# A change to a kernel

A Trainium2 kernel in Tile for eight cores. Each change is traced through the code before it is run; then its result is given, and at the end why.

## The inputs

From the reference program:

~~~python
kernel_name = 'mk_conv_seq_d1_conv_nchw384_r4_a9dfc2'
~~~

The reference program's inputs, by name, type and shape, before any split over the cores:

~~~text
x: bfloat16 [32, 96, 56, 56]
L0_conv_g1: bfloat16 [96]
L0_conv_b1: bfloat16 [96]
L0_conv_w_qkv: bfloat16 [96, 288]
L0_conv_b_qkv: bfloat16 [288]
L0_conv_w_proj: bfloat16 [96, 96]
L0_conv_b_proj: bfloat16 [96]
L0_conv_g2: bfloat16 [96]
L0_conv_b2: bfloat16 [96]
L0_conv_w_fc1: bfloat16 [96, 192]
L0_conv_b_fc1: bfloat16 [192]
L0_conv_w_fc2: bfloat16 [192, 96]
L0_conv_b_fc2: bfloat16 [96]
~~~

## The kernel

This version passes the check below.

~~~python
import numpy as np
import concourse.bass as bass
import concourse.tile as tile
from concourse import mybir
from concourse.libnrt import (
    PhysicalAddress,
    get_dma_mask_from_physical,
    logical_to_physical_core_id,
)
BF = mybir.dt.bfloat16
F32 = mybir.dt.float32
I32 = mybir.dt.int32
ACT = mybir.ActivationFunctionType
ALU = mybir.AluOpType
N_IMG = 4
C = 96
T = 3136
TP = 3584
BT = 392
PRE = "L0_conv_"
def input_shard_spec():
    return {"x": (("core_a", "core_b", "hbm"), None, None, None)}
def _constants():
    eye = np.eye(128, dtype=np.float32)
    center = np.eye(96, dtype=np.float32) - 1.0 / 96.0
    onehot = np.zeros((96, 7), np.float32)
    onehot[:, 3] = 1.0
    hmask = np.zeros((96, 4), np.float32)
    for p in range(96):
        hmask[p, (p // 8) % 4] = 1.0
    mj = np.zeros((96, 3, 64), np.float32)
    mi = np.zeros((96, 3, 4, 49), np.float32)
    reg = np.zeros((3, 49), np.int64)
    for r in range(7):
        for c in range(7):
            reg[0, r * 7 + c] = int(c >= 4)
            reg[1, r * 7 + c] = int(r >= 4)
            reg[2, r * 7 + c] = 2 * int(r >= 4) + int(c >= 4)
    for g in range(3):
        for t in range(3):
            for k in range(4):
                ind = (reg[t] == k).astype(np.float32)
                if not ind.any():
                    continue
                mj[32 * g + k, t, :49] = -100.0 * (1.0 - ind)
                mi[32 * g + k, t, :, :] = ind[None, :]
    return eye, center, onehot, hmask, mj.reshape(96, -1), mi.reshape(96, -1)
def kernel(tc, ins, outs):
    nc = tc.nc
    x_in = ins["x"]
    out = outs[0]
    P = lambda k: ins[PRE + k]
    stage = nc.dram_tensor("stage_in", [7, N_IMG, 2, C, T // 2], BF)
    from contextlib import ExitStack
    with ExitStack() as es:
        es.enter_context(nc.allow_low_precision(reason="bf16 activations"))
        const = es.enter_context(tc.tile_pool(name="const", bufs=1))
        sb = es.enter_context(tc.tile_pool(name="sb", bufs=2))
        dr = es.enter_context(tc.tile_pool(name="dr", bufs=2, space=bass.MemoryType.DRAM))
        psS = es.enter_context(tc.tile_pool(name="psS", bufs=2, space=bass.MemoryType.PSUM))
        psM = es.enter_context(tc.tile_pool(name="psM", bufs=4, space=bass.MemoryType.PSUM))
        def mm_psum(parts=128, cols=512, dt=F32):
            return psM.tile([parts, cols], dt, name="mm", tag="mm")
        xn = []
        for n in range(N_IMG):
            t = sb.tile([C, 56, 56], BF, name="xn")
            nc.sync.dma_start(out=t[:, 0:53, :], in_=x_in[n, :, 3:56, :])
            nc.sync.dma_start(out=t[:, 53:56, :], in_=x_in[n, :, 0:3, :])
            xn.append(t)
        eye, center, onehot, hmask, mj, mi = _constants()
        def const_load(name, arr, dt):
            src = nc.inline_tensor(arr, name=name + "_src")
            t = const.tile(list(arr.shape), dt, name=name)
            nc.gpsimd.dma_start(t[:], src[:])
            return t
        identb = const_load("identb", eye, BF)
        centf = const_load("centf", center, F32)
        oneh = const_load("oneh", onehot, BF)
        hm = const_load("hm", hmask, F32)
        mjt = const_load("mjt", mj, BF)
        mit = const_load("mit", mi, BF)
        def col_load(key, lo, hi):
            t16 = const.tile([hi - lo, 1], BF, name=f"{key}{lo}_h")
            nc.scalar.dma_start(out=t16[:], in_=P(key)[lo:hi].rearrange("(c o) -> c o", o=1))
            t = const.tile([hi - lo, 1], F32, name=f"{key}{lo}_f")
            nc.vector.tensor_copy(out=t[:], in_=t16[:])
            return t16, t
        wqkv_b = const.tile([C, 288], BF, name="wqkv_b")
        nc.scalar.dma_start(out=wqkv_b[:], in_=P("w_qkv")[:, :])
        wp = const.tile([C, C], BF, name="wp")
        nc.scalar.dma_start(out=wp[:], in_=P("w_proj")[:, :])
        w1_b = const.tile([C, 192], BF, name="w1_b")
        nc.scalar.dma_start(out=w1_b[:], in_=P("w_fc1")[:, :])
        w2a = const.tile([128, C], BF, name="w2a")
        nc.scalar.dma_start(out=w2a[:], in_=P("w_fc2")[0:128, :])
        w2b = const.tile([128, 2, C], BF, name="w2b")
        nc.vector.memset(w2b[:], 0.0)
        nc.scalar.dma_start(out=w2b[0:64, 0, :], in_=P("w_fc2")[128:192, :])
        nc.scalar.dma_start(out=w2b[64:128, 1, :], in_=P("w_fc2")[128:192, :])
        g1h, g1 = col_load("g1", 0, 96)
        b1h, b1 = col_load("b1", 0, 96)
        g2h, g2 = col_load("g2", 0, 96)
        b2h, b2 = col_load("b2", 0, 96)
        _, bq = col_load("b_qkv", 0, 96)
        _, bk = col_load("b_qkv", 96, 192)
        _, bv = col_load("b_qkv", 192, 288)
        _, bp = col_load("b_proj", 0, 96)
        _, bf1a = col_load("b_fc1", 0, 128)
        bf1b16 = const.tile([128, 1], BF, name="bf1b16")
        for h in range(2):
            nc.scalar.dma_start(out=bf1b16[64 * h:64 * h + 64, :],
                                in_=P("b_fc1")[128:192].rearrange("(c o) -> c o", o=1))
        _, bf2 = col_load("b_fc2", 0, 96)
        epsc = const.tile([128, 1], F32, name="epsc")
        nc.vector.memset(epsc[:], 1e-5)
        wgf = const.tile([C, 288], F32, name="wgf")
        nc.vector.tensor_scalar(out=wgf[:], in0=wqkv_b[:], scalar1=g1[:], scalar2=None, op0=ALU.mult)
        ps = mm_psum()
        nc.tensor.matmul(ps[0:96, 0:288], lhsT=centf[:], rhs=wgf[:], start=True, stop=True)
        wq = const.tile([C, 96], BF, name="wq")
        nc.vector.tensor_scalar(out=wq[:], in0=ps[0:96, 0:96], scalar1=8 ** -0.5, scalar2=None, op0=ALU.mult)
        wkv = const.tile([C, 192], BF, name="wkv")
        nc.vector.tensor_copy(out=wkv[:], in_=ps[0:96, 96:288])
        w1f = const.tile([C, 192], F32, name="w1f")
        nc.vector.tensor_scalar(out=w1f[:], in0=w1_b[:], scalar1=g2[:], scalar2=None, op0=ALU.mult)
        ps = mm_psum()
        nc.tensor.matmul(ps[0:96, 0:192], lhsT=centf[:], rhs=w1f[:], start=True, stop=True)
        w1 = const.tile([C, 192], BF, name="w1")
        nc.vector.tensor_copy(out=w1[:], in_=ps[0:96, 0:192])
        ps = mm_psum()
        for i in range(3):
            nc.tensor.matmul(ps[0:96, 2 * i:2 * i + 1], lhsT=wqkv_b[:, 96 * i:96 * i + 96], rhs=b1h[:],
                             start=True, stop=True)
        nc.tensor.matmul(ps[0:128, 8:9], lhsT=w1_b[:, 0:128], rhs=b2h[:], start=True, stop=True)
        nc.tensor.matmul(ps[0:64, 10:11], lhsT=w1_b[:, 128:192], rhs=b2h[:], start=True, stop=True)
        nc.tensor.matmul(ps[64:128, 10:11], lhsT=w1_b[:, 128:192], rhs=b2h[:], start=True, stop=True)
        qb = const.tile([C, 1], F32, name="qb")
        nc.vector.tensor_scalar(out=qb[:], in0=ps[0:96, 0:1], scalar1=bq[:], scalar2=8 ** -0.5,
                                op0=ALU.add, op1=ALU.mult)
        kb = const.tile([C, 1], F32, name="kb")
        nc.vector.tensor_scalar(out=kb[:], in0=ps[0:96, 2:3], scalar1=bk[:], scalar2=None, op0=ALU.add)
        vb = const.tile([C, 1], F32, name="vb")
        nc.vector.tensor_scalar(out=vb[:], in0=ps[0:96, 4:5], scalar1=bv[:], scalar2=None, op0=ALU.add)
        fb1a = const.tile([128, 1], F32, name="fb1a")
        nc.vector.tensor_scalar(out=fb1a[:], in0=ps[:, 8:9], scalar1=bf1a[:], scalar2=None, op0=ALU.add)
        fb1b = const.tile([128, 1], F32, name="fb1b")
        nc.vector.tensor_tensor(out=fb1b[:], in0=ps[:, 10:11], in1=bf1b16[:], op=ALU.add)
        wpf = const.tile([C, C], F32, name="wpf")
        nc.vector.tensor_copy(out=wpf[:], in_=wp[:])
        ps = mm_psum()
        nc.tensor.matmul(ps[0:96, 0:1], lhsT=wpf[:], rhs=vb[:], start=True, stop=True)
        pb = const.tile([C, 1], F32, name="pb")
        nc.vector.tensor_scalar(out=pb[:], in0=ps[0:96, 0:1], scalar1=bp[:], scalar2=None, op0=ALU.add)
        NB = 3
        kpads, vbds, pts = [], [], []
        for i in range(NB):
            t = const.tile([C, 8, 64], BF, name=f"kpad{i}")
            nc.gpsimd.memset(t[:], 0.0)
            kpads.append(t)
            t = const.tile([128, 4, 2, 12, 9], BF, name=f"vbd{i}")
            nc.gpsimd.memset(t[:], 0.0)
            nc.gpsimd.memset(t[0:49, :, 0, :, 8:9], 1.0)
            nc.gpsimd.memset(t[64:113, :, 1, :, 8:9], 1.0)
            vbds.append(t)
        NPT = 6
        for i in range(NPT):
            t = const.tile([128, 4 * 196 + 16], BF, name=f"pt{i}")
            nc.gpsimd.memset(t[:, 784:800], 1.0)
            pts.append(t)
        def padded(name, num, cols):
            ts = []
            for i in range(num):
                t = const.tile([C, cols], BF, name=f"{name}{i}")
                nc.gpsimd.memset(t[:, T:cols], 0.0)
                ts.append(t)
            return ts
        xss = padded("xs", 2, T + 16)
        xwp = padded("xw", 3, TP)
        fp = padded("f", 2, TP)
        xs2s = [const.tile([C, T], BF, name=f"xs2_{i}") for i in range(2)]
        qbds = []
        for i in range(2):
            t = const.tile([C, 4, T], BF, name=f"qbd{i}")
            (nc.vector if i == 0 else nc.gpsimd).memset(t[:], 0.0)
            qbds.append(t)
        ones = const.tile([C, 1], BF, name="ones")
        nc.vector.memset(ones[:], 1.0)
        def layernorm(src, dst):
            x2 = sb.tile([C, TP], BF, name="x2")
            nc.vector.tensor_tensor(out=x2[:], in0=src[:], in1=src[:], op=ALU.mult)
            st = mm_psum()
            for part, s in enumerate((src, x2)):
                v = s[:].rearrange("p (a c) -> p c a", c=28)
                for c in range(28):
                    k = part * 28 + c
                    nc.tensor.matmul(st[:, k:k + 1], lhsT=v[:, c, :], rhs=ones[:], start=True, stop=True)
            ms = sb.tile([128, 56], F32, name="ms")
            nc.vector.tensor_scalar(out=ms[:], in0=st[:, 0:56], scalar1=1.0 / 96, scalar2=None, op0=ALU.mult)
            var = sb.tile([128, 28], F32, name="var")
            sq = sb.tile([128, 28], F32, name="sq")
            y = sb.tile([128, 28], F32, name="y")
            nc.vector.tensor_tensor(out=sq[:], in0=ms[:, 0:28], in1=ms[:, 0:28], op=ALU.mult)
            nc.vector.tensor_tensor(out=var[:], in0=ms[:, 28:56], in1=sq[:], op=ALU.subtract)
            nc.vector.tensor_scalar(out=var[:], in0=var[:], scalar1=0.0, scalar2=1e-5, op0=ALU.max, op1=ALU.add)
            nc.vector.tensor_scalar(out=y[:].bitcast(I32), in0=var[:].bitcast(I32), scalar1=1, scalar2=None,
                                    op0=ALU.logical_shift_right)
            nc.vector.tensor_scalar(out=y[:].bitcast(I32), in0=y[:].bitcast(I32), scalar1=-1.0,
                                    scalar2=float(0x5F3759DF), op0=ALU.mult, op1=ALU.add)
            r = sb.tile([128, 28], BF, name="rr")
            for it in range(3):
                nc.vector.tensor_tensor(out=sq[:], in0=y[:], in1=y[:], op=ALU.mult)
                nc.vector.scalar_tensor_tensor(out=sq[:], in0=sq[:], scalar=-0.5, in1=var[:], op0=ALU.mult,
                                               op1=ALU.mult)
                nc.vector.scalar_tensor_tensor(out=(r if it == 2 else y)[:], in0=sq[:], scalar=1.5, in1=y[:],
                                               op0=ALU.add, op1=ALU.mult)
            rd = dr.tile([112, 28], BF, name="rd")
            nc.sync.dma_start(out=rd[:], in_=r[0:112, :])
            rb = sb.tile([C, T], BF, name="rb")
            nc.sync.dma_start(out=rb[:], in_=rd[:].rearrange("a b -> (a b)").partition_broadcast(C))
            yield
            for h in range(2):
                hs = slice(h * 1568, h * 1568 + 1568)
                nc.vector.tensor_tensor(out=dst[:, hs], in0=src[:, hs], in1=rb[:, hs], op=ALU.mult)
                yield
        def permute(n):
            xw = xwp[n % 3]
            d = xw[:, 0:T].rearrange("p (wr wc r c) -> p wr wc r c", wr=8, wc=8, r=7)
            s = xn[n][:].rearrange("p (wr r) c -> p wr r c", r=7)
            for wr in range(8):
                o_ = d[:, wr, 0:7].rearrange("p w r c -> p r w c")
                i_ = s[:, wr, :, 3:52].rearrange("p r (w c) -> p r w c", c=7)
                if n == 0 and wr % 2:
                    nc.vector.tensor_copy(out=o_, in_=i_)
                else:
                    nc.gpsimd.tensor_copy(out=o_, in_=i_)
                if wr % 2:
                    yield
            nc.gpsimd.tensor_copy(out=d[:, :, 7, :, 0:4], in_=s[:, :, :, 52:56])
            nc.gpsimd.tensor_copy(out=d[:, :, 7, :, 4:7], in_=s[:, :, :, 0:3])
            yield
        cnt = {"b": 0, "pt": 0}
        def qproj(n, xs):
            qt = sb.tile([C, T], BF, name="qt")
            for b in range(8):
                ps = mm_psum()
                nc.tensor.matmul(ps[0:96, 0:BT], lhsT=wq[:], rhs=xs[:, b * BT:b * BT + BT], start=True, stop=True)
                nc.vector.tensor_scalar(out=qt[:, b * BT:(b + 1) * BT], in0=ps[0:96, 0:BT], scalar1=qb[:],
                                        scalar2=None, op0=ALU.add)
                if b % 4 == 3:
                    hs = slice((b - 3) * BT, (b + 1) * BT)
                    for r in range(4):
                        for g in range(3):
                            rows = slice(32 * g + 8 * r, 32 * g + 8 * r + 8)
                            nc.sync.dma_start(out=qbds[n % 2][rows, r, hs], in_=qt[rows, hs])
                    yield
        def band(n, wr):
            xw, xs, f, qbd = xwp[n % 3], xss[n % 2], fp[n % 2], qbds[n % 2]
            t0 = wr * BT
            kp = kpads[cnt["b"] % NB]
            vbd = vbds[cnt["b"] % NB]
            cnt["b"] += 1
            ps = mm_psum()
            nc.tensor.matmul(ps[0:96, 0:BT], lhsT=wkv[:, 0:96], rhs=xs[:, t0:t0 + BT], start=True, stop=True)
            nc.vector.tensor_copy(out=kp[:, :, 0:49], in_=ps[0:96, 0:BT].rearrange("p (w j) -> p w j", j=49))
            ps = mm_psum()
            wins = [[(dp * 4 + y), (dp * 4 + 2 + y)] for dp in range(2) for y in range(2)]
            for pr in range(4):
                for w in range(2):
                    win = wins[pr][w]
                    nc.tensor.matmul(ps[64 * w:64 * w + 64, 96 * pr:96 * pr + 96],
                                     lhsT=xs[:, t0 + win * 49:t0 + win * 49 + 64], rhs=wkv[:, 96:192],
                                     start=True, stop=True)
            for w in range(2):
                s = slice(64 * w, 64 * w + 49)
                (nc.vector.tensor_copy if w else nc.scalar.copy)(out=vbd[s, :, w, :, 0:8],
                                      in_=ps[s, 0:384].rearrange("p (a h d) -> p a h d", a=4, h=12))
            ptg = []
            for g in range(3):
                S = psS.tile([128, 2, 512], F32, name="S")
                gs = slice(32 * g, 32 * g + 32)
                for pr in range(4):
                    for w in range(2):
                        win = wins[pr][w]
                        o = S[64 * w:64 * w + 64, pr // 2, (pr % 2) * 196:(pr % 2) * 196 + 196]
                        mt = (1 if wr == 7 else -1) if win < 7 else (2 if wr == 7 else 0)
                        nc.tensor.matmul(o, lhsT=kp[gs, win, :],
                                         rhs=qbd[gs, :, t0 + win * 49:t0 + win * 49 + 49],
                                         start=True, stop=(mt < 0))
                        if mt >= 0:
                            nc.tensor.matmul(o, lhsT=mjt[gs, mt * 64:mt * 64 + 64],
                                             rhs=mit[gs, mt * 196:mt * 196 + 196], start=False, stop=True)
                pt = pts[cnt["pt"] % NPT]
                cnt["pt"] += 1
                nc.scalar.activation(out=pt[:, 0:784].rearrange("p (a c) -> p a c", a=2), in_=S[:, :, 0:392],
                                     func=ACT.Exp)
                ptg.append(pt)
            ps = mm_psum()
            ov = ps[:, 0:432].rearrange("p (a w h e) -> p a w h e", a=2, w=2, h=12)
            for dp in range(2):
                for h in range(12):
                    for y in range(2):
                        pr = dp * 2 + y
                        c0 = pr * 196 + (h % 4) * 49
                        nc.tensor.matmul(ov[64 * y:64 * y + 64, dp, :, h, :],
                                         lhsT=ptg[h // 4][:, c0:c0 + 64], rhs=vbd[:, pr, :, h, :],
                                         start=True, stop=True)
            rs = sb.tile([128, 48], F32, name="rs", bufs=3)
            o2 = ps[:, 0:432].rearrange("p (b e) -> p b e", e=9)
            nc.vector.reciprocal(out=rs[:].rearrange("p (b o) -> p b o", o=1), in_=o2[:, :, 8:9])
            on = sb.tile([128, 4, 96], BF, name="on", bufs=3)
            nc.vector.tensor_tensor(out=on[:].rearrange("p a (h d) -> p (a h) d", d=8), in0=o2[:, :, 0:8],
                                    in1=rs[:].rearrange("p (b o) -> p b o", o=1).to_broadcast([128, 48, 8]),
                                    op=ALU.mult)
            pt_ = mm_psum(128, 512, BF)
            for a in range(4):
                nc.tensor.transpose(pt_[0:96, 128 * a:128 * a + 128], on[:, a, :], identb[:])
            ot = sb.tile([C, BT], BF, name="ot", bufs=3)
            nc.scalar.copy(out=ot[:].rearrange("p (w i) -> p w i", i=49),
                                  in_=pt_[0:96, :].rearrange("p (w i) -> p w i", i=64)[:, :, 0:49])
            ps = mm_psum()
            nc.tensor.matmul(ps[0:96, 0:BT], lhsT=wp[:], rhs=ot[:], start=True, stop=True)
            nc.vector.scalar_tensor_tensor(out=f[:, t0:t0 + BT], in0=ps[0:96, 0:BT], scalar=pb[:],
                                           in1=xw[:, t0:t0 + BT], op0=ALU.add, op1=ALU.add)
        def ln2(n):
            yield from layernorm(fp[n % 2], xs2s[n % 2])
        def mlp(n):
            f, xs2 = fp[n % 2], xs2s[n % 2]
            for half in range(2):
                ow = sb.tile([C, 28, 56], BF, name="ow")
                for bp2 in range(2):
                    t0 = half * 1568 + bp2 * 784
                    hb = mm_psum()
                    h1s = []
                    for k in range(2):
                        ha = mm_psum()
                        nc.tensor.matmul(ha[:, 0:BT], lhsT=w1[:, 0:128], rhs=xs2[:, t0 + k * BT:t0 + k * BT + BT],
                                         start=True, stop=True)
                        nc.tensor.matmul(hb[64 * k:64 * k + 64, 0:BT], lhsT=w1[:, 128:192],
                                         rhs=xs2[:, t0 + k * BT:t0 + k * BT + BT], start=True, stop=True)
                        h1 = sb.tile([128, BT], BF, name="h1", bufs=4)
                        nc.scalar.activation(out=h1[:], in_=ha[:, 0:BT], func=ACT.Gelu, bias=fb1a[:])
                        h1s.append(h1)
                    h2 = sb.tile([128, BT], BF, name="h2", bufs=2)
                    nc.scalar.activation(out=h2[:], in_=hb[:, 0:BT], func=ACT.Gelu, bias=fb1b[:])
                    for k in range(2):
                        tt = t0 + k * BT
                        ps = mm_psum()
                        nc.tensor.matmul(ps[0:96, 0:BT], lhsT=w2a[:], rhs=h1s[k][:], start=True, stop=False)
                        nc.tensor.matmul(ps[0:96, 0:BT], lhsT=w2b[:, k, :], rhs=h2[:], start=False, stop=True)
                        o = sb.tile([C, BT], BF, name="o", bufs=3)
                        nc.vector.scalar_tensor_tensor(out=o[:], in0=ps[0:96, 0:BT], scalar=bf2[:],
                                                       in1=f[:, tt:tt + BT], op0=ALU.add, op1=ALU.add)
                        lr = (bp2 * 2 + k) * 7
                        d = ow[:, lr:lr + 7, :]
                        s = o[:].rearrange("p (w r c) -> p r w c", w=8, r=7)
                        nc.gpsimd.tensor_copy(out=d[:, :, 3:52].rearrange("p r (w c) -> p r w c", c=7),
                                              in_=s[:, :, 0:7, :])
                        nc.gpsimd.tensor_copy(out=d[:, :, 52:56], in_=s[:, :, 7, 0:4])
                        nc.gpsimd.tensor_copy(out=d[:, :, 0:3], in_=s[:, :, 7, 4:7])
                yield n, half, ow
        groups = [list(range(8))]
        tcc = es.enter_context(tc.collective(replica_groups=groups, shared_outs=[stage[:]], sems=2 * N_IMG))
        def rows_out(imgs, half):
            if half == 0:
                return [((0, 28), (3, 31))]
            return [((0, 25), (31, 56)), ((25, 28), (0, 3))]
        def emit_out(n, half, ow):
            ch = n * 2 + half
            if ow is not None:
                for (a0, a1), (i0, i1) in rows_out(n, half):
                    nc.sync.dma_start(out=out[n, :, i0:i1, :], in_=ow[:, a0:a1, :])
            for arm in tc.SwitchCoreId([mybir.EngineType.Pool, mybir.EngineType.SP], n=256):
                rank = arm.logical % 8
                base = arm.logical - rank
                phys = [logical_to_physical_core_id(base + r, arm.node_id_4) for r in range(8)]
                pa = PhysicalAddress.from_phys(phys[0], node_id=arm.node_id_4)
                if rank:
                    if ow is not None:
                        tcc.remote_dma(stage[rank - 1, n, half], ow[:].rearrange("p a b -> p (a b)"),
                                       remote_sem=tcc.sems[ch], pid=pa.pnc, routing_id=pa.rid,
                                       dma_engine_mask=get_dma_mask_from_physical(phys[rank], phys[0]))
                elif ch > 0:
                    if ch == 1:
                        tcc.wait_entry_barrier(synchronizes=[stage[:]])
                    pn, ph = divmod(ch - 1, 2)
                    inc = sum(bin(get_dma_mask_from_physical(phys[r], phys[0])).count("1") for r in range(1, 8))
                    tcc.wait_inc(tcc.sems[ch - 1], inc, acquire=[stage[:, pn, ph]])
                    for (a0, a1), (i0, i1) in rows_out(pn, ph):
                        dst = out[:, :, i0:i1, :].rearrange("(r m) c a b -> m c r (a b)", m=4)[pn, :, 1:8, :]
                        src = stage[:, pn, ph, :, a0 * 56:a1 * 56].rearrange("r c t -> c r t")
                        nc.sync.dma_start(out=dst, in_=src)
        def prep(n):
            yield from permute(n)
            yield from layernorm(xwp[n % 3], xss[n % 2])
            yield from qproj(n, xss[n % 2])
        def drain(g):
            for _ in g:
                pass
        def step(g, k=1):
            for _ in range(k):
                next(g, None)
        with tc.manual_schedule(engines={mybir.EngineType.Activation}):
            drain(prep(0))
            for n in range(N_IMG + 1):
                nxt = prep(n + 1) if n + 1 < N_IMG else iter(())
                l2 = ln2(n - 1) if n else iter(())
                for b in range(8):
                    if n < N_IMG:
                        band(n, b)
                    if b == 0:
                        step(l2)
                    if b == 2:
                        drain(l2)
                    if b == 3 and n:
                        for item in mlp(n - 1):
                            emit_out(*item)
                    step(nxt, 2)
                drain(nxt)
            emit_out(N_IMG, 0, None)
~~~

## The check

Each version is built for the chip and then run in the instruction-level simulator with its race detector on. The run must end, and the outputs must be finite and agree with the reference within bounds. A version can fail by a data race, a semaphore race, a deadlock, NaN or inf, wrong values, a read of memory that it has not written, or a refusal by the build. The simulator fills memory that was never written with NaN and refuses most reads of bytes that still belong to an earlier tile. Tile gives a tile its slot at its first write; tiles of one tag take their slots in the order in which the code first writes them, while other ready work may be reordered; a deadlock over slots is found when the kernel is built.

## Change 1, to the kernel above

~~~diff
--- before.py
+++ after.py
@@ -185,42 +185,53 @@
             qbds.append(t)
         ones = const.tile([C, 1], BF, name="ones")
         nc.vector.memset(ones[:], 1.0)
-        def layernorm(src, dst):
-            x2 = sb.tile([C, TP], BF, name="x2")
-            nc.vector.tensor_tensor(out=x2[:], in0=src[:], in1=src[:], op=ALU.mult)
+        def layernorm(src, dst, halves):
+            h0, nc_ = halves[0], 14 * len(halves)
+            c0 = h0 * 1568
+            ntok = 112 * nc_
+            w = 128 * nc_
+            x2 = sb.tile([C, TP], BF, name="x2", bufs=2)
+            for k in range(len(halves)):
+                q = slice(c0 + k * (w // len(halves)), c0 + (k + 1) * (w // len(halves)))
+                o = slice(q.start - c0, q.stop - c0)
+                nc.vector.tensor_tensor(out=x2[:, o], in0=src[:, q], in1=src[:, q], op=ALU.mult)
+                yield
             st = mm_psum()
-            for part, s in enumerate((src, x2)):
-                v = s[:].rearrange("p (a c) -> p c a", c=28)
-                for c in range(28):
-                    k = part * 28 + c
+            for part, sv in enumerate((src[:, c0:c0 + w], x2[:, 0:w])):
+                v = sv.rearrange("p (a c) -> p c a", c=nc_)
+                for c in range(nc_):
+                    k = part * nc_ + c
                     nc.tensor.matmul(st[:, k:k + 1], lhsT=v[:, c, :], rhs=ones[:], start=True, stop=True)
             ms = sb.tile([128, 56], F32, name="ms")
-            nc.vector.tensor_scalar(out=ms[:], in0=st[:, 0:56], scalar1=1.0 / 96, scalar2=None, op0=ALU.mult)
-            var = sb.tile([128, 28], F32, name="var")
-            sq = sb.tile([128, 28], F32, name="sq")
-            y = sb.tile([128, 28], F32, name="y")
-            nc.vector.tensor_tensor(out=sq[:], in0=ms[:, 0:28], in1=ms[:, 0:28], op=ALU.mult)
-            nc.vector.tensor_tensor(out=var[:], in0=ms[:, 28:56], in1=sq[:], op=ALU.subtract)
-            nc.vector.tensor_scalar(out=var[:], in0=var[:], scalar1=0.0, scalar2=1e-5, op0=ALU.max, op1=ALU.add)
-            nc.vector.tensor_scalar(out=y[:].bitcast(I32), in0=var[:].bitcast(I32), scalar1=1, scalar2=None,
+            nc.vector.tensor_scalar(out=ms[:, 0:2 * nc_], in0=st[:, 0:2 * nc_], scalar1=1.0 / 96, scalar2=None,
+                                    op0=ALU.mult)
+            yield
+            var = sb.tile([128, 28], F32, name="var")[:, 0:nc_]
+            sq = sb.tile([128, 28], F32, name="sq")[:, 0:nc_]
+            y = sb.tile([128, 28], F32, name="y")[:, 0:nc_]
+            r = sb.tile([128, 28], BF, name="rr")[:, 0:nc_]
+            nc.vector.tensor_tensor(out=sq, in0=ms[:, 0:nc_], in1=ms[:, 0:nc_], op=ALU.mult)
+            nc.vector.tensor_tensor(out=var, in0=ms[:, nc_:2 * nc_], in1=sq, op=ALU.subtract)
+            nc.vector.tensor_scalar(out=var, in0=var, scalar1=0.0, scalar2=1e-5, op0=ALU.max, op1=ALU.add)
+            nc.vector.tensor_scalar(out=y.bitcast(I32), in0=var.bitcast(I32), scalar1=1, scalar2=None,
                                     op0=ALU.logical_shift_right)
-            nc.vector.tensor_scalar(out=y[:].bitcast(I32), in0=y[:].bitcast(I32), scalar1=-1.0,
+            nc.vector.tensor_scalar(out=y.bitcast(I32), in0=y.bitcast(I32), scalar1=-1.0,
                                     scalar2=float(0x5F3759DF), op0=ALU.mult, op1=ALU.add)
-            r = sb.tile([128, 28], BF, name="rr")
             for it in range(3):
-                nc.vector.tensor_tensor(out=sq[:], in0=y[:], in1=y[:], op=ALU.mult)
-                nc.vector.scalar_tensor_tensor(out=sq[:], in0=sq[:], scalar=-0.5, in1=var[:], op0=ALU.mult,
-                                               op1=ALU.mult)
-                nc.vector.scalar_tensor_tensor(out=(r if it == 2 else y)[:], in0=sq[:], scalar=1.5, in1=y[:],
+                nc.vector.tensor_tensor(out=sq, in0=y, in1=y, op=ALU.mult)
+                nc.vector.scalar_tensor_tensor(out=sq, in0=sq, scalar=-0.5, in1=var, op0=ALU.mult, op1=ALU.mult)
+                nc.vector.scalar_tensor_tensor(out=r if it == 2 else y, in0=sq, scalar=1.5, in1=y,
                                                op0=ALU.add, op1=ALU.mult)
-            rd = dr.tile([112, 28], BF, name="rd")
-            nc.sync.dma_start(out=rd[:], in_=r[0:112, :])
+            rd = dr.tile([112, 28], BF, name="rd")[:, 0:nc_]
+            nc.sync.dma_start(out=rd, in_=r[0:112])
             rb = sb.tile([C, T], BF, name="rb")
-            nc.sync.dma_start(out=rb[:], in_=rd[:].rearrange("a b -> (a b)").partition_broadcast(C))
-            yield
-            for h in range(2):
-                hs = slice(h * 1568, h * 1568 + 1568)
-                nc.vector.tensor_tensor(out=dst[:, hs], in0=src[:, hs], in1=rb[:, hs], op=ALU.mult)
+            nc.sync.dma_start(out=rb[:, 0:ntok], in_=rd.unsqueeze(0).to_broadcast([C, 112, nc_]))
+            yield
+            yield
+            for k in range(len(halves)):
+                o = slice(k * 1568, k * 1568 + 1568)
+                q = slice(c0 + k * 1568, c0 + k * 1568 + 1568)
+                nc.vector.tensor_tensor(out=dst[:, q], in0=src[:, q], in1=rb[:, o], op=ALU.mult)
                 yield
         def permute(n):
             xw = xwp[n % 3]
@@ -240,124 +251,139 @@
             yield
         cnt = {"b": 0, "pt": 0}
         def qproj(n, xs):
-            qt = sb.tile([C, T], BF, name="qt")
+            qt = sb.tile([C, T], BF, name="qt", bufs=1)
             for b in range(8):
                 ps = mm_psum()
                 nc.tensor.matmul(ps[0:96, 0:BT], lhsT=wq[:], rhs=xs[:, b * BT:b * BT + BT], start=True, stop=True)
-                nc.vector.tensor_scalar(out=qt[:, b * BT:(b + 1) * BT], in0=ps[0:96, 0:BT], scalar1=qb[:],
-                                        scalar2=None, op0=ALU.add)
+                nc.scalar.activation(out=qt[:, b * BT:(b + 1) * BT], in_=ps[0:96, 0:BT], func=ACT.Identity,
+                                     bias=qb[:])
                 if b % 4 == 3:
                     hs = slice((b - 3) * BT, (b + 1) * BT)
                     for r in range(4):
                         for g in range(3):
                             rows = slice(32 * g + 8 * r, 32 * g + 8 * r + 8)
                             nc.sync.dma_start(out=qbds[n % 2][rows, r, hs], in_=qt[rows, hs])
-                    yield
-        def band(n, wr):
-            xw, xs, f, qbd = xwp[n % 3], xss[n % 2], fp[n % 2], qbds[n % 2]
-            t0 = wr * BT
-            kp = kpads[cnt["b"] % NB]
-            vbd = vbds[cnt["b"] % NB]
-            cnt["b"] += 1
+                yield
+        WINS = [[(dp * 4 + y), (dp * 4 + 2 + y)] for dp in range(2) for y in range(2)]
+        kps, vs, ops, ons, ots, ptg = {}, {}, {}, {}, {}, {}
+        def kv(i):
+            n, wr = divmod(i, 8)
+            xs, t0 = xss[n % 2], wr * BT
+            kp, vbd = kpads[i % NB], vbds[i % NB]
             ps = mm_psum()
             nc.tensor.matmul(ps[0:96, 0:BT], lhsT=wkv[:, 0:96], rhs=xs[:, t0:t0 + BT], start=True, stop=True)
             nc.vector.tensor_copy(out=kp[:, :, 0:49], in_=ps[0:96, 0:BT].rearrange("p (w j) -> p w j", j=49))
             ps = mm_psum()
-            wins = [[(dp * 4 + y), (dp * 4 + 2 + y)] for dp in range(2) for y in range(2)]
             for pr in range(4):
                 for w in range(2):
-                    win = wins[pr][w]
+                    win = WINS[pr][w]
                     nc.tensor.matmul(ps[64 * w:64 * w + 64, 96 * pr:96 * pr + 96],
                                      lhsT=xs[:, t0 + win * 49:t0 + win * 49 + 64], rhs=wkv[:, 96:192],
                                      start=True, stop=True)
             for w in range(2):
                 s = slice(64 * w, 64 * w + 49)
-                (nc.vector.tensor_copy if w else nc.scalar.copy)(out=vbd[s, :, w, :, 0:8],
-                                      in_=ps[s, 0:384].rearrange("p (a h d) -> p a h d", a=4, h=12))
-            ptg = []
-            for g in range(3):
-                S = psS.tile([128, 2, 512], F32, name="S")
-                gs = slice(32 * g, 32 * g + 32)
-                for pr in range(4):
-                    for w in range(2):
-                        win = wins[pr][w]
-                        o = S[64 * w:64 * w + 64, pr // 2, (pr % 2) * 196:(pr % 2) * 196 + 196]
-                        mt = (1 if wr == 7 else -1) if win < 7 else (2 if wr == 7 else 0)
-                        nc.tensor.matmul(o, lhsT=kp[gs, win, :],
-                                         rhs=qbd[gs, :, t0 + win * 49:t0 + win * 49 + 49],
-                                         start=True, stop=(mt < 0))
-                        if mt >= 0:
-                            nc.tensor.matmul(o, lhsT=mjt[gs, mt * 64:mt * 64 + 64],
-                                             rhs=mit[gs, mt * 196:mt * 196 + 196], start=False, stop=True)
-                pt = pts[cnt["pt"] % NPT]
-                cnt["pt"] += 1
-                nc.scalar.activation(out=pt[:, 0:784].rearrange("p (a c) -> p a c", a=2), in_=S[:, :, 0:392],
-                                     func=ACT.Exp)
-                ptg.append(pt)
-            ps = mm_psum()
-            ov = ps[:, 0:432].rearrange("p (a w h e) -> p a w h e", a=2, w=2, h=12)
+                (nc.vector.tensor_copy if w else nc.scalar.copy)(
+                    out=vbd[s, :, w, :, 0:8], in_=ps[s, 0:384].rearrange("p (a h d) -> p a h d", a=4, h=12))
+        def scores(i, g):
+            n, wr = divmod(i, 8)
+            qbd, t0, kp = qbds[n % 2], wr * BT, kpads[i % NB]
+            S = psS.tile([128, 2, 512], F32, name="S")
+            gs = slice(32 * g, 32 * g + 32)
+            for pr in range(4):
+                for w in range(2):
+                    win = WINS[pr][w]
+                    o = S[64 * w:64 * w + 64, pr // 2, (pr % 2) * 196:(pr % 2) * 196 + 196]
+                    mt = (1 if wr == 7 else -1) if win < 7 else (2 if wr == 7 else 0)
+                    nc.tensor.matmul(o, lhsT=kp[gs, win, :], rhs=qbd[gs, :, t0 + win * 49:t0 + win * 49 + 49],
+                                     start=True, stop=(mt < 0))
+                    if mt >= 0:
+                        nc.tensor.matmul(o, lhsT=mjt[gs, mt * 64:mt * 64 + 64],
+                                         rhs=mit[gs, mt * 196:mt * 196 + 196], start=False, stop=True)
+            pt = pts[(3 * i + g) % NPT]
+            nc.scalar.activation(out=pt[:, 0:784].rearrange("p (a c) -> p a c", a=2), in_=S[:, :, 0:392],
+                                 func=ACT.Exp)
+            ptg[i, g] = pt
+        def pv(i, g):
+            if g == 0:
+                ops[i] = mm_psum()
+            ov = ops[i][:, 0:432].rearrange("p (a w h e) -> p a w h e", a=2, w=2, h=12)
             for dp in range(2):
-                for h in range(12):
+                for h in range(4 * g, 4 * g + 4):
                     for y in range(2):
                         pr = dp * 2 + y
                         c0 = pr * 196 + (h % 4) * 49
-                        nc.tensor.matmul(ov[64 * y:64 * y + 64, dp, :, h, :],
-                                         lhsT=ptg[h // 4][:, c0:c0 + 64], rhs=vbd[:, pr, :, h, :],
-                                         start=True, stop=True)
+                        nc.tensor.matmul(ov[64 * y:64 * y + 64, dp, :, h, :], lhsT=ptg[i, g][:, c0:c0 + 64],
+                                         rhs=vbds[i % NB][:, pr, :, h, :], start=True, stop=True)
+        def norm(i):
+            o2 = ops.pop(i)[:, 0:432].rearrange("p (b e) -> p b e", e=9)
             rs = sb.tile([128, 48], F32, name="rs", bufs=3)
-            o2 = ps[:, 0:432].rearrange("p (b e) -> p b e", e=9)
             nc.vector.reciprocal(out=rs[:].rearrange("p (b o) -> p b o", o=1), in_=o2[:, :, 8:9])
             on = sb.tile([128, 4, 96], BF, name="on", bufs=3)
             nc.vector.tensor_tensor(out=on[:].rearrange("p a (h d) -> p (a h) d", d=8), in0=o2[:, :, 0:8],
                                     in1=rs[:].rearrange("p (b o) -> p b o", o=1).to_broadcast([128, 48, 8]),
                                     op=ALU.mult)
+            ons[i] = on
+        def transp(i):
             pt_ = mm_psum(128, 512, BF)
+            on = ons.pop(i)
             for a in range(4):
                 nc.tensor.transpose(pt_[0:96, 128 * a:128 * a + 128], on[:, a, :], identb[:])
             ot = sb.tile([C, BT], BF, name="ot", bufs=3)
             nc.scalar.copy(out=ot[:].rearrange("p (w i) -> p w i", i=49),
-                                  in_=pt_[0:96, :].rearrange("p (w i) -> p w i", i=64)[:, :, 0:49])
+                           in_=pt_[0:96, :].rearrange("p (w i) -> p w i", i=64)[:, :, 0:49])
+            ots[i] = ot
+        def proj(i):
+            n, wr = divmod(i, 8)
+            t0 = wr * BT
             ps = mm_psum()
-            nc.tensor.matmul(ps[0:96, 0:BT], lhsT=wp[:], rhs=ot[:], start=True, stop=True)
-            nc.vector.scalar_tensor_tensor(out=f[:, t0:t0 + BT], in0=ps[0:96, 0:BT], scalar=pb[:],
-                                           in1=xw[:, t0:t0 + BT], op0=ALU.add, op1=ALU.add)
-        def ln2(n):
-            yield from layernorm(fp[n % 2], xs2s[n % 2])
-        def mlp(n):
+            nc.tensor.matmul(ps[0:96, 0:BT], lhsT=wp[:], rhs=ots.pop(i)[:], start=True, stop=True)
+            nc.vector.scalar_tensor_tensor(out=fp[n % 2][:, t0:t0 + BT], in0=ps[0:96, 0:BT], scalar=pb[:],
+                                           in1=xwp[n % 3][:, t0:t0 + BT], op0=ALU.add, op1=ALU.add)
+        def ln2(n, half):
+            yield from layernorm(fp[n % 2], xs2s[n % 2], [half])
+        def mlp(n, half):
             f, xs2 = fp[n % 2], xs2s[n % 2]
-            for half in range(2):
-                ow = sb.tile([C, 28, 56], BF, name="ow")
-                for bp2 in range(2):
-                    t0 = half * 1568 + bp2 * 784
-                    hb = mm_psum()
-                    h1s = []
-                    for k in range(2):
-                        ha = mm_psum()
-                        nc.tensor.matmul(ha[:, 0:BT], lhsT=w1[:, 0:128], rhs=xs2[:, t0 + k * BT:t0 + k * BT + BT],
-                                         start=True, stop=True)
-                        nc.tensor.matmul(hb[64 * k:64 * k + 64, 0:BT], lhsT=w1[:, 128:192],
-                                         rhs=xs2[:, t0 + k * BT:t0 + k * BT + BT], start=True, stop=True)
-                        h1 = sb.tile([128, BT], BF, name="h1", bufs=4)
-                        nc.scalar.activation(out=h1[:], in_=ha[:, 0:BT], func=ACT.Gelu, bias=fb1a[:])
-                        h1s.append(h1)
-                    h2 = sb.tile([128, BT], BF, name="h2", bufs=2)
-                    nc.scalar.activation(out=h2[:], in_=hb[:, 0:BT], func=ACT.Gelu, bias=fb1b[:])
-                    for k in range(2):
-                        tt = t0 + k * BT
-                        ps = mm_psum()
-                        nc.tensor.matmul(ps[0:96, 0:BT], lhsT=w2a[:], rhs=h1s[k][:], start=True, stop=False)
-                        nc.tensor.matmul(ps[0:96, 0:BT], lhsT=w2b[:, k, :], rhs=h2[:], start=False, stop=True)
-                        o = sb.tile([C, BT], BF, name="o", bufs=3)
-                        nc.vector.scalar_tensor_tensor(out=o[:], in0=ps[0:96, 0:BT], scalar=bf2[:],
-                                                       in1=f[:, tt:tt + BT], op0=ALU.add, op1=ALU.add)
-                        lr = (bp2 * 2 + k) * 7
-                        d = ow[:, lr:lr + 7, :]
-                        s = o[:].rearrange("p (w r c) -> p r w c", w=8, r=7)
-                        nc.gpsimd.tensor_copy(out=d[:, :, 3:52].rearrange("p r (w c) -> p r w c", c=7),
-                                              in_=s[:, :, 0:7, :])
-                        nc.gpsimd.tensor_copy(out=d[:, :, 52:56], in_=s[:, :, 7, 0:4])
-                        nc.gpsimd.tensor_copy(out=d[:, :, 0:3], in_=s[:, :, 7, 4:7])
-                yield n, half, ow
+            ow = sb.tile([C, 28, 56], BF, name="ow")
+            h1s, h2s = {}, {}
+            def up(bp2):
+                t0 = half * 1568 + bp2 * 784
+                hb = mm_psum()
+                for k in range(2):
+                    ha = mm_psum()
+                    nc.tensor.matmul(ha[:, 0:BT], lhsT=w1[:, 0:128], rhs=xs2[:, t0 + k * BT:t0 + k * BT + BT],
+                                     start=True, stop=True)
+                    nc.tensor.matmul(hb[64 * k:64 * k + 64, 0:BT], lhsT=w1[:, 128:192],
+                                     rhs=xs2[:, t0 + k * BT:t0 + k * BT + BT], start=True, stop=True)
+                    h1 = sb.tile([128, BT], BF, name="h1", bufs=4)
+                    nc.scalar.activation(out=h1[:], in_=ha[:, 0:BT], func=ACT.Gelu, bias=fb1a[:])
+                    h1s[bp2, k] = h1
+                h2 = sb.tile([128, BT], BF, name="h2", bufs=2)
+                nc.scalar.activation(out=h2[:], in_=hb[:, 0:BT], func=ACT.Gelu, bias=fb1b[:])
+                h2s[bp2] = h2
+            def down(bp2):
+                for k in range(2):
+                    tt = half * 1568 + bp2 * 784 + k * BT
+                    ps = mm_psum()
+                    nc.tensor.matmul(ps[0:96, 0:BT], lhsT=w2a[:], rhs=h1s[bp2, k][:], start=True, stop=False)
+                    nc.tensor.matmul(ps[0:96, 0:BT], lhsT=w2b[:, k, :], rhs=h2s[bp2][:], start=False, stop=True)
+                    o = sb.tile([C, BT], BF, name="o", bufs=3)
+                    nc.vector.scalar_tensor_tensor(out=o[:], in0=ps[0:96, 0:BT], scalar=bf2[:],
+                                                   in1=f[:, tt:tt + BT], op0=ALU.add, op1=ALU.add)
+                    lr = (bp2 * 2 + k) * 7
+                    d = ow[:, lr:lr + 7, :]
+                    sv = o[:].rearrange("p (w r c) -> p r w c", w=8, r=7)
+                    nc.gpsimd.tensor_copy(out=d[:, :, 3:52].rearrange("p r (w c) -> p r w c", c=7),
+                                          in_=sv[:, :, 0:7, :])
+                    nc.gpsimd.tensor_copy(out=d[:, :, 52:56], in_=sv[:, :, 7, 0:4])
+                    nc.gpsimd.tensor_copy(out=d[:, :, 0:3], in_=sv[:, :, 7, 4:7])
+            up(0)
+            yield
+            up(1)
+            yield
+            down(0)
+            yield
+            down(1)
+            emit_out(n, half, ow)
         groups = [list(range(8))]
         tcc = es.enter_context(tc.collective(replica_groups=groups, shared_outs=[stage[:]], sems=2 * N_IMG))
         def rows_out(imgs, half):
@@ -390,8 +416,7 @@
                         src = stage[:, pn, ph, :, a0 * 56:a1 * 56].rearrange("r c t -> c r t")
                         nc.sync.dma_start(out=dst, in_=src)
         def prep(n):
-            yield from permute(n)
-            yield from layernorm(xwp[n % 3], xss[n % 2])
+            yield from layernorm(xwp[n % 3], xss[n % 2], [0, 1])
             yield from qproj(n, xss[n % 2])
         def drain(g):
             for _ in g:
@@ -399,21 +424,56 @@
         def step(g, k=1):
             for _ in range(k):
                 next(g, None)
-        with tc.manual_schedule(engines={mybir.EngineType.Activation}):
+        NBAND = 8 * N_IMG
+        prev_half = []
+        def slot(i, extra):
+            live = i < NBAND
+            if live:
+                scores(i, 0)
+            if i:
+                pv(i - 1, 2)
+                norm(i - 1)
+            if i + 1 < NBAND:
+                kv(i + 1)
+            if live:
+                scores(i, 1)
+            extra()
+            if i:
+                transp(i - 1)
+            if live:
+                pv(i, 0)
+                scores(i, 2)
+            extra()
+            if i:
+                proj(i - 1)
+            if live:
+                pv(i, 1)
+        with tc.manual_schedule(engines={mybir.EngineType.Activation, mybir.EngineType.PE, mybir.EngineType.DVE}):
+            drain(permute(0))
             drain(prep(0))
-            for n in range(N_IMG + 1):
-                nxt = prep(n + 1) if n + 1 < N_IMG else iter(())
-                l2 = ln2(n - 1) if n else iter(())
-                for b in range(8):
-                    if n < N_IMG:
-                        band(n, b)
-                    if b == 0:
-                        step(l2)
-                    if b == 2:
-                        drain(l2)
-                    if b == 3 and n:
-                        for item in mlp(n - 1):
-                            emit_out(*item)
-                    step(nxt, 2)
-                drain(nxt)
+            drain(permute(1))
+            kv(0)
+            nxt = iter(())
+            lns = iter(())
+            for i in range(NBAND + 1):
+                n, b = divmod(i, 8)
+                if b == 0 and n + 1 < N_IMG:
+                    nxt = prep(n + 1)
+                if b == 1 and n + 2 < N_IMG:
+                    drain(permute(n + 2))
+                lns = ln2(n, 0) if b == 5 else ln2(n - 1, 1) if b == 1 and n else lns
+                def extra():
+                    step(nxt)
+                    step(lns)
+                slot(i, extra)
+                if b == 7 and n < N_IMG:
+                    drain(nxt)
+                if b == 4 and n:
+                    drain(lns)
+                    drain(mlp(n - 1, 1))
+                if b == 7 and n < N_IMG:
+                    drain(lns)
+                    drain(mlp(n, 0))
+            drain(ln2(N_IMG - 1, 1))
+            drain(mlp(N_IMG - 1, 1))
             emit_out(N_IMG, 0, None)
~~~

### Trace

1. The hunks, in order.
 - `layernorm` takes `halves`. It sets `nc_`, `c0`, `ntok = 112 * nc_` and `w = 128 * nc_`, and touches `x2`, `st` (tag mm), `ms`/`var`/`sq`/`y`/`rr` column slices, `rd`, `rb` and more yields.
 - `qproj`: `qt` gets `bufs=1`, evacuation moves to `nc.scalar.activation` with Identity, and there is a yield per block.
 - `band` is cut into `kv`, `scores`, `pv`, `norm`, `transp` and `proj`, indexed by a global band `i`, with kpads/vbds `i % 3` and pts `(3 * i + g) % 6`. The output bank `ops[i]` now lives across slots.
 - `ln2` and `mlp` work per half; `mlp` splits into `up`/`down` and calls `emit_out`.
 - `prep` loses `permute`.
 - The driver becomes `slot`/`extra`, and `manual_schedule` now covers Activation, PE and DVE.

2. Sizes in `layernorm`. For `[0, 1]`: c0 = 0, nc_ = 28, ntok = 3136, w = 3584 = TP, x2 in two 1792-column pieces. For `[0]`: c0 = 0, nc_ = 14, ntok = 1568, w = 1792. For `[1]`: c0 = 1568, w = 1792, columns 1568 to 3360. So a half covers 112 useful groups of 14 tokens plus 16 groups (224 columns) of surplus. Question: who has written the surplus 224 columns? For half 1 they are 3136 to 3360, and `nc.gpsimd.memset(t[:, T:cols], 0.0)` wrote 3136 to 3584 in `fp`. That half closes. Half 0 is left for step 8.

3. PSUM slots of tag mm, four of them, one bank each. PE, ACT and DVE follow code order, so a tile needs a slot while at most three older tiles have later uses. `ops[i]` spans from `pv(i, 0)` in slot i to `norm(i)` in slot i+1. Beside it: `kv` uses each ps and evacuates it, `st` is read by `ms` before its yield, and `proj` and `qproj` use one each. In `up`, hb and one ha are open, the first ha being read by its Gelu before the second is written. The maximum is three. S has two slots, each read by its Exp in the same call. No cycle is formed.

4. Rotating constants. `scores(i, 0)` runs before `pv(i-1, 2)`: it writes pts index 3i mod 6, while the pv reads 3i - 1 mod 6. For i = 1 these are 3 and 2; for i = 2, 0 and 5. `kv(i + 1)` writes kpads/vbds (i+1) mod 3 after `pv(i-1, 2)`, and i-1 is another index. Distinct. In `pv`, every matmul has start=True and stop=True with disjoint columns, so the clearing of the whole zero region's bits that the Trainium skill's PSUM page describes costs nothing: nothing later adds there.

5. `xwp` across images. At i = 9, `permute(3)` writes xwp[0]. The last reader of image 0, `proj(7)`, was issued in slot 8. At i = 1, `permute(2)` writes xwp[2], unused so far. `prep(n+1)` starts at b = 0 with its image already permuted: `permute(1)` precedes the loop and `permute(2)` precedes i = 8. Tile orders the accesses themselves.

6. Progress of `nxt`. The two-half layernorm yields 2 + 1 + 2 + 2 = 7 times, qproj 8 times. Two steps per slot: xs is complete at step 7 (b = 3), and the last block is step 15 (b = 7), with `drain(nxt)` after. `kv(8)` in slot 7 finds xs written, and `scores(8, 0)` in slot 8 finds qbd issued. `qt` with one slot waits only for DMAs of the previous image. `x2` and `rb` have two slots and at most two layernorms open (prep and ln2).

7. The rb DMA: out `rb[:, 0:ntok]` is [96, 1568], in is `rd.unsqueeze(0).to_broadcast([C, 112, nc_])`, [96, 112, 14]. Element counts and order agree (a outer, c inner, token a·14 + c). Whether the builder demands equal ranks is not shown, so this cannot be settled; it stays a risk of refusal. `rd` half columns read only what `out=rd` wrote. Identity with a [96, 1] fp32 bias is an ordinary activation from PSUM.

8. Half 0 of `ln2`, first trip. At i = 5, `lns = ln2(n, 0) if b == 5`, n = 0. In `slot(5, extra)` the first `extra()` runs `step(lns)`, which issues `in0=src[:, q], in1=src[:, q]` with q = 0 to 1792, src = fp[0]. Which columns of fp[0] exist? `proj(i - 1)` in slots 1 to 4 wrote bands 0 to 3, columns 0 to 1568. Band 4, columns 1568 to 1960, is written by `proj(4)`, which sits in slot 5 after the second `extra()`. The setup memset covers only 3136 to 3584. So columns 1568 to 1792 of fp[0] have no writer before this DVE read.

9. Can the order be turned? Both the multiply and the final `scalar_tensor_tensor` of `proj` are DVE instructions, and DVE is in the manual schedule, so code order holds: the read comes first, on every schedule. The second step then also uses the same columns as `lhsT=v[:, c, :]`, whose column a = 112 to 127 are tokens 1568 to 1791, again before `proj(4)`. fp is a const tile with its own slot, never used before image 0, so the bytes hold the NaN fill.

10. Does the NaN reach an output? Each token is one output row of `st`, so NaN stays on partitions 112 to 127, and `r[0:112]` drops them. The output values could survive. The read itself, and the arithmetic on NaN in x2, st and ms, remain. Image 1 repeats it in fp[1] at i = 13; at images 2 and 3 the columns hold older finite data.

11. Remaining places. `ln2(n-1, 1)` starts at b = 1 after `proj` of band 7 in slot 8n. `mlp` h1 has four slots and four live tiles, h2 two and two. `emit_out` keeps ch order 0 to 7: (n, 0) at b = 7, (n, 1) at the following b = 4, the last after the loop. These close.

12. Weighing. The only certain fault is the read of fp[0] columns 1568 to 1792 before their first write, in slot 5. A refusal of the rb DMA's shapes would come earlier, but no line shows it. NaN on the way is the same event seen one instruction later. The forecast is failure by a read of memory that was never written.

Verdict before the run: it reads memory that it has not written, or goes out of bounds (chance of passing: 8 in 100).

### Result

The version read memory that it had not written, or went out of bounds.

~~~text
concourse.bass_interp.WorkerFailure: Worker process crashed during simulation: 1 (exit code 1), 2 (exit code 1), 3 (exit code 1), 4 (exit code 1), 5 (exit code 1), 6 (exit code 1), 7 (exit code 1), 8 (exit code 1)
Worker 1 raised RuntimeError: Attempt to read data for sbuf tensor f0_266 (id: 72) accessed memory that's partially uninitialized
(The other workers' errors are in this exception's `raised`, and on stderr.)
~~~

## Trying a fix

Step 8 found this fault: `f0_266` is `fp[0]`, and the half-0 square in slot 5 reads its unwritten columns 1568 to 1792. Those surplus groups need defined values, as 3136 to 3584 have. Zeroing them once in both `fp` tiles keeps the schedule; `fp[1]` has the same gap.

~~~diff
--- before.py
+++ after.py
@@ -178,4 +178,6 @@
         xwp = padded("xw", 3, TP)
         fp = padded("f", 2, TP)
+        for t in fp:
+            nc.gpsimd.memset(t[:, 1568:1792], 0.0)
         xs2s = [const.tile([C, T], BF, name=f"xs2_{i}") for i in range(2)]
         qbds = []
~~~

Every column of the half-0 read then has a writer, and Tile orders the memset, the DVE read and `proj(4)`. The surplus tokens land on partitions 112 to 127, which `r[0:112]` drops, so stale finite data in later images is harmless. No space is added. The remaining risk is a fault later than slot 5, in the new handling of halves or in the sends, which the crash hid; the counts of yields and slots show none. Chance of passing: 88 in 100.

The patched version passed the check.

The patched version passed, so in the simulator zeros in columns 1568 to 1792 suffice for images 0 and 1, the first users of `fp[0]` and `fp[1]`, and nothing behind the crash fails; it was not run on a chip. The patch cures the fault: every byte of the half-0 read has a writer. It adds two small Pool memsets at setup and leaves the change's order of work as it is. The zeros feed only rows that `r[0:112]` drops, so they supply defined bytes and mend no output value. Reading only the 112 useful groups, with `st` and what follows cut to 112 rows, was another place.

## Why change 1 failed

The deciding rule, no read of unwritten bytes, is the simulator's. Before the change, `ln2` ran after all eight bands, so only the memset padding followed the tokens; half 0 ends in mid-buffer, where the next columns are band 4's, and `proj` of band 4 comes after the read. In images 0 and 1 nothing had written those columns yet.

On a chip (not run) the stale tokens fill `st` rows 112 to 127, which `r[0:112]` drops. The Trainium skill says that VectorE lanes have no cross-lane path, so outputs would likely be unharmed.

The trace in hindsight. The forecast was right, and steps 8 and 9 decided it. Step 7 left the shapes of the `rb` DMA open; since the workers crashed during simulation, the build had accepted them. Step 3's view that no slot cycle forms also fits a finished build. Step 10's claim that outputs could survive the NaN stays untested, because the patched version has zeros there. That version passed, so no second fault was hidden.

To carry over. When a padded whole-buffer pass is split into halves, check that each half's rounded-up read width lands on bytes already written, since the old tail padding serves only the last half.
